# A change to a kernel

A Trainium2 kernel in raw Bass. Each change is traced through the code before it is run; then its result is given, and at the end why.

## The inputs

From the reference program:

~~~python
kernel_name = 'mk_seq_preln_d1_jaxref_r8_9fd931'
~~~

The reference program's inputs, by name, type and shape:

~~~text
L0_attn_x: float32 [16, 256, 128]
L0_attn_W_kv: float32 [128, 32]
L0_attn_g_kv: float32 [32]
L0_attn_W_kdec: float32 [32, 128]
L0_attn_W_vdec: float32 [32, 128]
L0_attn_W_q: float32 [128, 64]
L0_attn_W_qdec: float32 [64, 128]
L0_attn_W_krope: float32 [128, 512]
L0_attn_W_qrope: float32 [64, 512]
L0_attn_W_o: float32 [128, 128]
L0_ffn_phi_w: float32 [2048, 128]
L0_ffn_phi_b: float32 [2048]
L0_ffn_expert_w: float32 [64, 128, 128]
L0_ffn_expert_b: float32 [64, 128]
~~~

## The kernel

This version passes the check below. Parts that the changes do not touch are left out, as marked.

~~~python
import concourse.bass as bass
from concourse import mybir
from contextlib import ExitStack
F32 = mybir.dt.float32
F32R = mybir.dt.float32r
BF16 = mybir.dt.bfloat16
F16 = mybir.dt.float16
ALU = mybir.AluOpType
ACT = mybir.ActivationFunctionType
AX = mybir.AxisListType
BATCH, T, D = 16, 256, 128
HEADS, HD, ROPE = 16, 8, 32
QR, KVR = 64, 32
# ... lines 14 to 16 left out
NS = EXPERTS * SLOTS
HALF, HALF_E = NS // 2, EXPERTS // 2
TILES = BATCH * T // 128
# ... lines 20 to 23 left out
CHUNK = 512
STEPS = BATCH * T // CHUNK
NCH = NS // 128
def wait(eng, sem, value):
    if isinstance(value, int) and value <= 0:
        return
    eng.wait_ge(sem, value)
class Chain:
    def __init__(self, eng, sem):
        self.eng, self.sem, self.per, self.n, self.base = eng, sem, None, 0, 0
# ... lines 34 to 37 left out
    def link(self, ins, meanwhile=None):
# ... lines 39 to 45 left out
def layer_kernel(nc, x, w_qkv, w_k, w_q, w_kcv, w_qc, g_kv, w_o, phi_t, phi_b, exp_w, exp_b,
                 c_ident, c_rope, c_mask, c_ones, c_same, c_dshift, c_cshift, c_expert,
                 content_d, rope_d, max_d, out):
    with ExitStack() as stack:
        def sb(name, shape, dt=F32):
            return stack.enter_context(nc.sbuf_tensor(name, shape, dt))
        x2 = sb("x2", [128, TILES, D])
# ... lines 53 to 55 left out
        ident = sb("ident", [128, 128])
        raw = sb("raw", [128, NS])
# ... lines 58 to 66 left out
        mcT, yt, shift_c, same, mc = attention_and_dispatch(
            nc, stack, x, w_qkv, w_k, w_q, w_kcv, w_qc, g_kv, w_o, phi_t, phi_b, exp_w, exp_b,
            c_ident, c_rope, c_mask, c_same, c_dshift, c_cshift, c_expert, content_d, rope_d, x2,
            xn2, xT2h, xT2l, ident, raw, high, low, e, md, mdT, den, rden, even)
        combine(nc, x2, even, xT2h, xT2l, ident, raw, high, low, mcT, yt, shift_c, same, mc, out)
def attention_and_dispatch(nc, outer, x, w_qkv, w_k, w_q, w_kcv, w_qc, g_kv, w_o, phi_t, phi_b,
                           exp_w, exp_b, c_ident, c_rope, c_mask, c_same, c_dshift, c_cshift,
                           c_expert, content_d, rope_d, x2, xn2, xT2h, xT2l, ident, raw, high, low,
                           e, md, mdT, den_d, rden_d, even):
    with ExitStack() as stack, ExitStack() as first:
# ... lines 77 to 80 left out
        def sem(name):
            return stack.enter_context(nc.semaphore(name))
# ... lines 83 to 86 left out
        wkh, wkl, wqh, wql = high[:, 0:1024], low[:, 0:1024], high[:, 1024:], low[:, 1024:]
        gain = sb("gain", [128, 1])
        wqkv = sb("wqkv", [128, QR + KVR])
        wlh, wll = sb("wlh", [128, 2 * QR + KVR], F32R), sb("wll", [128, 2 * QR + KVR], F32R)
        wqch, wqcl = sb("wqch", [128, 128], F32R), sb("wqcl", [128, 128], F32R)
# ... lines 92 to 114 left out
        cf = sb("cf", [128, 2 * T])
        ch, cl = sb("ch", [128, 2 * T], F16), sb("cl", [128, 2 * T], F16)
        qs = [sb(f"qs{i}", [128, HEADS, T], F16) for i in range(2)]
        ks = [sb(f"ks{i}", [128, HEADS, T], F16) for i in range(2)]
# ... lines 119 to 139 left out
        thT = later("thT", [128, 2, 4, 128])
        st, mo = later("st_d", [128, 8, 6]), later("mo_d", [128, 8, 2])
        sv, power_d = later("sv_d", [128, 2, 8]), later("power_d", [128, 8])
        sr, nb_d = later("sr_d", [128, 2, 8]), later("nb_d", [128, 2, 8])
        score = pb("score", [128, 4, 512])
        sums = pb("sums", [128, 1024])
        acc, proj = sums[:, 0:512], sums[:, 512:1024]
        pre, post = pb("pre", [128, 512]), pb("post", [128, 512])
# ... lines 148 to 153 stand in the diff
        first_loaded, loaded, x_first = sem("first_loaded"), sem("weights_loaded"), sem("x_first")
# ... lines 155 to 160 stand in the diff
        c_set, weights_ready = sem("chain_setup"), sem("weights_ready")
        c_ln1, mom1, rstd1_ready, nb1_ready = (sem("chain_ln1"), sem("moments1"), sem("rstd1"),
                                               sem("nb1"))
        c_ln2, mom2, rstd2_ready, nb2_ready = (sem("chain_ln2"), sem("moments2"), sem("rstd2"),
                                               sem("nb2"))
        var_ready, var2_ready, skv_ready = sem("var_ready"), sem("var2_ready"), sem("skv_ready")
        xn_ready, xT_ps, xTh_ready, xTl_ready = (sem("xn_ready"), sem("xT_ps"), sem("xTh_ready"),
                                                 sem("xTl_ready"))
# ... lines 169 to 172 left out
        proj_done, proj_read = sem("proj_done"), sem("proj_read")
# ... lines 174 to 216 left out
            sem("x_ps"), sem("sx_ready"), sem("th_ready"), sem("th_ps"), sem("thT_ready"),
            sem("d_y_ps"), sem("d_y_ready"))
        xs = raw
        TILE_STEPS = 2 * TILES + 3
        WITH = [(LAST - 1, 2), (LAST - 1, 6), (LAST - 1, 7)] + [(LAST, s) for s in range(8)]
        def tile_at(k, s):
            return WITH.index((k, s)) if (k, s) in WITH else None
        def made(u, lag):
# ... lines 225 to 231 stand in the diff
                step(k, k % 2, {lead: 0 <= k + lead < BATCH for lead in range(-3, 4)})
        def weighed(s):
            return (-1, s + 2) if s < 6 else (0, s - 6)
        LATE = ()
        def unit_heads(u):
            for e in range(2):
                g = 2 * (u % 2) + e
                yield g, e, 8 * (u // 4) + 2 * g + (u // 2) % 2
        CONTENT = 4
        PHI_AT = [(BATCH - 2, 5), (BATCH - 2, 7), (BATCH - 1, 1), (BATCH - 1, 3)]
        def phi_chunk(k, s):
            return PHI_AT.index((k, s)) if (k, s) in PHI_AT else None
        CHUNKS = [(0, 0), (0, 1), (1, 0), (1, 1), None, (0, 2), (0, 3), (1, 2), (1, 3)]
        AT_SLOT = [(1, 5), (1, 6), (1, 7), (1, 8), (2, 0), (2, 1), (2, 2), (2, 3)]
        with nc.Block() as block:
# ... lines 247 to 258 stand in the diff
                    sp.dma_start(craw[64 * i:64 * i + 64, 0, :], w_qc).then_inc(loaded, 16)
                for half in range(2):
                    sp.dma_start(wo[64 * half:64 * half + 64, :],
                                 w_o.rearrange("(g e c) n -> e g c n", g=GROUPS, e=2)[half]
                                 ).then_inc(loaded, 16)
                sp.dma_start(x2[:, 4:10, :], x_v[:, 4:10, :]).then_inc(x_rest, 16)
                sp.dma_start(x2[:, 10:, :], x_v[:, 10:, :]).then_inc(x_rest, 16)
                def step(k, par, has):
# ... lines 267 to 270 left out
                    def send(p, half, side, buf, part, sent):
                        sp.dma_start(rope_at(p, side, part)[half].rearrange("r g n -> g r n"),
                                     buf[:, :]).then_inc(sent, 16)
                    def send_hi(b, p, half, side):
                        wait(sp, rope_hi, 4 * b + 2 * half + side + 1)
                        send(p, half, side, rh[side], 0, hi_out[side])
                    def send_lo(b, p, half, side):
                        wait(sp, rope_lo, 4 * b + 2 * half + side + 1)
                        send(p, half, side, rl[side], 1, lo_out[side])
                    def fetch(b, p, half):
                        heads = slice(8 * half, 8 * half + 8)
                        arrived = stack_in[half][p]
                        for side, dst, rows in ((0, ks[p], ((0, 64), (32,))),
                                                (1, qs[p], ((0, 32), (64,)))):
                            for part, out_done in ((0, hi_out), (1, lo_out)):
                                wait(sp, out_done[side], 16 * (2 * b + half + 1))
                                src = rope_at(p, side, part)[half]
                                for r in rows[part]:
                                    sp.dma_start(dst[r:r + 32, heads, :].rearrange(
                                                     "p h t -> p (h t)"),
                                                 src.rearrange("r g n -> r (g n)")
                                                 ).then_inc(arrived, 16)
                        wait(sp, content_out, 32 * (b + 1))
                        for side, dst, parts in ((0, ks[p], (0, 1, 0)), (1, qs[p], (0, 0, 1))):
                            for i, part in enumerate(parts):
                                src = content_d[p, part].rearrange("p n -> (p n)").rearrange(
                                        "(s e d n) -> s e d n", s=2, e=2, d=HD)[1 - side, half]
                                sp.dma_start(dst[96 + 8 * i:104 + 8 * i, heads, :].rearrange(
                                                 "p h t -> p (h t)"),
                                             src).then_inc(arrived, 16)
                    if has[1]:
                        send_lo(k + 1, nxt, 0, 0)
                        send_hi(k + 1, nxt, 0, 1)
                        wait(sp, content_lo, k + 2)
                        for part, buf in ((0, ch), (1, cl)):
                            sp.dma_start(content_d[nxt, part].rearrange("p n -> (p n)").rearrange(
# ... lines 307 to 310 left out
                        if k == -1:
                            sp.wait_ge(filled, 2)
                            sp.wait_ge(filled_late, 2)
                        wait(sp, st_done, 8 * (k - 1) + 4)
# ... lines 315 to 317 left out
                    if has[1]:
                        send_hi(k + 1, nxt, 1, 1)
                        send_lo(k + 1, nxt, 1, 1)
                        wait(sp, st_done, 8 * k)
# ... lines 322 to 324 left out
                    if k == 0:
                        sp.wait_ge(weights_ready, 1)
                        sp.dma_start(raw[:, :], phi_t).then_inc(phi_in, 16)
                        sp.dma_start(bias[:, :], phi_b.unsqueeze(0)).then_inc(phi_in, 16)
                    if k == BATCH:
                        sp.wait_ge(phi_ps, 4)
                        sp.dma_start(raw[0:ROWS, HALF:], c_dshift).then_inc(shift_in, 16)
                steps(step)
                sp.wait_ge(xT2l_ready, BATCH)
                sp.dma_start(same[:, :], c_same).then_inc(c_in, 16)
                sp.dma_start(rawc[:, :], c_cshift).then_inc(c_in, 16)
                sp.dma_start(ew[:, :, :], exp_w.rearrange("n d h -> d n h")).then_inc(ew_in, 16)
                by_place = exp_b.rearrange("(c i) h -> i c h", i=4)
                for i in range(4):
                    sp.dma_start(eb[32 * i:32 * i + 32, :, :], by_place[i].unsqueeze(0)
                                 .broadcast_to([32, NCH, D])).then_inc(eb_in, 16)
                sp.wait_ge(shift_in, 16)
            @block.gpsimd
            def _(pool):
# ... lines 344 to 349 left out
                for n, (place, value) in enumerate(fills):
                    pool.memset(place, value).then_inc(zeroed, 1)
                    pool.wait_ge(zeroed, n + 1)
# ... lines 353 to 361 left out
                def step(k, par, has):
                    def inverse_root(dst, src, ready, done, turn):
                        wait(pool, ready, turn)
                        pool.tensor_tensor(dst[:, :], src[:, :], power[:, :],
# ... lines 366 to 376 left out
                    def add(b, side, half):
                        turn = 4 * b + 2 * half + side
                        wait(pool, proj_read, 9 * b + (5 * half + 2 * side + 2))
# ... lines 380 to 383 left out
                    def rest(b, side, half):
# ... lines 385 to 387 left out
                        pool.tensor_tensor(rl[side][:, :], rot[side][:, :], rh[side][:, :],
                                           ALU.subtract).then_inc(rope_lo, 1)
                    if k == -2:
                        pool.wait_ge(cast, 3)
                        pool.memset(differ[0:1, 0:127], -1.0).then_inc(zeroed, 1)
                        pool.memset(pairs(ks[1]), MINUS_ONES).then_inc(filled_late, 1)
                        pool.memset(pairs(qs[1]), 0.0).then_inc(filled_late, 1)
                        pool.wait_ge(filled_late, 2)
                    for s in range(8):
# ... lines 397 to 411 left out
                        if s == 1 and has[1]:
                            wait(pool, content_hi, k + 2)
                            wait(pool, content_out, 32 * (k + 1))
                            pool.tensor_tensor(cl[:, :], cf[:, :], ch[:, :],
                                               ALU.subtract).then_inc(content_lo, 1)
# ... lines 417 to 432 left out
                for u in range(len(WITH), TILE_STEPS):
                    tile(u)
                for half in range(2):
                    pool.wait_ge(sv_ready, half + 1)
                    pool.tensor_tensor(sr[:, half, :], sv[:, half, :], power_d[:, :],
                                       ALU.pow).then_inc(sr_ready, 1)
            @block.scalar
# ... lines 440 to 458 stand in the diff
                    for i in range(2):
                        act.activation(mask[:, i, :], maskf[:, :], ACT.Copy).then_inc(cast, 1)
                def tile(u):
                    if u == 0:
                        act.wait_ge(shift_in, 16)
                        act.activation(shift, raw[0:ROWS, HALF:], ACT.Copy).then_inc(d_cast, 1)
                    if made(u, 1):
# ... lines 466 to 468 left out
                        act.activation(mdT[:, b, :], turn_md, ACT.Copy).then_inc(mdT_ready, 1)
# ... lines 470 to 473 left out
                        if u > TILES:
                            t = u - 1 - TILES
                            act.wait_ge(mc_ps, t + 1)
                            act.activation(mcT[:, 128 * t:128 * t + 128], turn_mc,
                                           ACT.Copy).then_inc(mcT_ready, 1)
                def step(k, par, has):
# ... lines 480 to 489 left out
                    def rotary_hi(b, side, half):
# ... lines 491 to 493 left out
                        act.activation(rh[side][:, :], rot[side][:, :],
                                       ACT.Copy).then_inc(rope_hi, 1)
                    def maxima_out(b, p, half):
# ... lines 497 to 499 left out
                        act.activation(mT[half][:, :], max_at[half][:, :],
                                       ACT.Copy).then_inc(mT_ready, 1)
                        wait(act, mT_ready, turn + 1)
                        act.dma_start(qs[p][120:121, 8 * half:8 * half + 8, :],
                                      mT[half][:, :]).then_inc(m_in, 16)
                    def normalise(dst, b, scale, shift, ready, done):
                        wait(act, ready, b + 1)
                        for i in range(2):
                            ins = act.activation(dst(i), x2[:, 2 * b + i, :], ACT.Identity,
                                                 bias=shift[:, i:i + 1], scale=scale[:, i:i + 1])
                        ins.then_inc(done, 1)
                    for s in range(8):
                        if s == 4 and has[0]:
                            maxima_out(k, par, 0)
# ... lines 514 to 520 stand in the diff
                            act.activation(accs[:, :], acc[:, :], ACT.Copy).then_inc(accs_ready, 1)
                        exps(s)
                        if s == 0 and has[-1]:
                            maxima_out(k - 1, 1 - par, 1)
                        if s == 0 and has[1]:
                            wait(act, proj_read, 9 * (k + 1) + CONTENT + 1)
                            wait(act, content_out, 32 * (k + 1))
                            act.activation(ch[:, :], cf[:, :], ACT.Copy).then_inc(content_hi, 1)
                        if s == slot(k, 0) and has[-2]:
                            wait(act, oT_ps, k - 1)
                            wait(act, y_ps, k - 2)
                            act.activation(outT[:, :], post[:, 0:T],
                                           ACT.Copy).then_inc(outT_ready, 1)
                        if s == 0 and has[1]:
                            rotary_hi(k + 1, 1, 0)
                        if s == 1 and has[2]:
# ... lines 537 to 539 left out
                            act.activation(xTh[:, :], pre[:, 0:T], ACT.Copy).then_inc(xTh_ready, 1)
                        if k == -2 and s == 1:
                            prepare()
                        if s == 3 and has[1]:
                            rotary_hi(k + 1, 0, 1)
                        if s == 3 and has[2]:
                            wait(act, lat_ps, k + 3)
                            wait(act, proj_done, 9 * (k + 1))
                            act.activation(lq[par][:, :], pre[:, T:2 * T],
                                           ACT.Copy).then_inc(qh_ready, 1)
# ... lines 550 to 557 left out
                        if s == 5 and has[2]:
# ... lines 559 to 561 left out
                            for i in range(2):
                                ins = act.activation(
                                    kvn[:, i], lat[:, KVR * i:KVR * i + KVR].unsqueeze(1)
                                    .broadcast_to([128, 4, KVR]), ACT.Copy,
# ... lines 566 to 569 left out
                        if s == 6 and has[2]:
                            wait(act, kvT_ps, k + 3)
                            wait(act, v_ps, k + 1)
                            act.activation(lkv[par][:, :], pre[:, 0:T],
                                           ACT.Copy).then_inc(kvh_ready, 1)
                        if s == slot(k, 6) and has[-2]:
                            wait(act, xT2_ps, k - 1)
                            act.activation(xT2h[:, T * (k - 2):T * (k - 1)], post[:, 0:T],
                                           ACT.Copy).then_inc(xT2h_ready, 1)
                        if s == 7 and has[1]:
                            wait(act, v_ps, k + 2)
                            wait(act, pv_done, 4 * k)
                            for c in range(2):
                                ins = act.activation(
                                    vp[1 - par][:, :, c, :, 16 * c:16 * c + 8],
                                    pre[:, T:].rearrange("p (i c h d) -> p i c h d", i=2, c=2,
                                                         h=8)[:, :, c], ACT.Copy)
                            ins.then_inc(v_ready, 1)
                        if s == 7 and has[2]:
                            rotary_hi(k + 2, 0, 0)
                        j = phi_chunk(k, s)
                        if j is not None:
                            act.wait_ge(phi_ps, j + 1)
                            act.activation(high[:, 512 * j:512 * j + 512], proj[:, :],
                                           ACT.Copy).then_inc(high_ready, 1)
# ... lines 595 to 600 stand in the diff
                steps(step)
                for u in range(len(WITH), TILE_STEPS):
                    tile(u)
                act.wait_ge(c_in, 32)
                act.activation(shift_c[:, :], rawc[:, :], ACT.Copy).then_inc(shift_cast, 1)
                def tanh(g):
                    half = g // 2
                    act.wait_ge(sx_ready, half + 1)
# ... lines 609 to 615 left out
                def turned(g):
                    act.wait_ge(th_ps, g + 1)
                    wait(act, d_y_ps, g - 1)
                    act.activation(thT[:, g % 2].rearrange("p i t -> p (i t)"),
                                   turned_bank(g), ACT.Copy).then_inc(thT_ready, 1)
# ... lines 621 to 631 left out
                    exp0(c)
                tanh(2)
                exp0(4)
                tanh(3)
                turned(2)
                exp0(5)
                turned(3)
                for c in range(6, NCH):
# ... lines 640 to 648 stand in the diff
                                                             e=2, c=2)
                        dst = cgain[:, part, :].rearrange(
                            "p (e d g c) -> p e d g c" if part == 0 else "p (c e g d) -> p c e g d",
                            e=2, g=GROUPS, c=2)
                        for c in range(2):
                            at = (slice(None),) * 4 + (c,) if part == 0 else (slice(None), c)
                            ins = dve.tensor_scalar(dst[at], src[at], gain[:, 0:1],
                                                    float(KVR) ** 0.5, ALU.mult, ALU.mult)
                    setup.link(ins)
                    setup.link(dve.tensor_copy(wkcv[:, :, :], cgain[:, :, :]))
# ... lines 659 to 673 stand in the diff
                        if made(u, 2):
                            dve.wait_ge(den_sum, u - 1)
                            wait(dve, scaled, u - 3)
                            dve.reciprocal(rden_d[:, u % 2, :], den_d[:, :]).then_inc(e_sums, 1)
                    if made(u, 0):
                        lg = logits_of(u)
                        dve.wait_ge(lg_done, u + 1)
                        wait(dve, md_ps, u)
# ... lines 682 to 731 left out
                def step(k, par, has):
# ... lines 733 to 744 left out
                                              mx[:, half, 2, :], ALU.max).then_inc(mx_ready, 1)
                    def rotate(s):
                        lead, m = AT_SLOT[s]
                        if not has[lead]:
                            return
                        b, (side, c) = k + lead, CHUNKS[m]
                        wait(dve, proj_done, 9 * b + m + 1)
# ... lines 752 to 758 stand in the diff
                            ins = dve.bn_stats(stats[:, i, :], x2[:, 2 * b + i, :])
                        ins.then_inc(chain, 1)
                    def moments_of(b, stats, chain, moments, passed, var, done):
                        wait(dve, chain, b + 1)
                        for i in range(2):
                            ins = dve.bn_aggr(moments[:, i, :], stats[:, i, :])
                        ins.then_inc(passed, 1)
# ... lines 766 to 772 left out
                    for s in range(8):
# ... lines 774 to 786 left out
                        if s == 0 and has[0]:
                            maxima(s)
                        if s == 3 and has[-2]:
                            moments_of(k - 2, stats2, c_ln2, moments2, mom2, var2, var2_ready)
                        rotate(s)
                        if s == 1 and has[2]:
                            wait(dve, xTh_ready, k + 3)
# ... lines 794 to 801 stand in the diff
                            dve.tensor_tensor(x2[:, at, :], post[:, T:].rearrange(
                                                  "p (i d) -> p i d", i=2), x2[:, at, :],
                                              ALU.add).then_inc(x2_ready, 1)
                            wait(dve, x2_ready, k - 1)
                            stats_of(k - 2, stats2, c_ln2)
                        if s == 3 and has[2]:
                            wait(dve, qh_ready, k + 3)
                            wait(dve, ssum_ready, k + 3)
                            dve.tensor_tensor(lq[par][64:128, :], pre[64:128, T:2 * T],
                                              lq[par][64:128, :].bitcast(F32),
# ... lines 812 to 817 stand in the diff
                            if k + 3 < 2:
                                dve.wait_ge(x_first, 16)
                            else:
                                dve.wait_ge(x_rest, 32)
                            stats_of(k + 3, stats, c_ln1)
                            moments_of(k + 3, stats, c_ln1, moments, mom1, var, var_ready)
                        if s == 6 and has[2]:
                            wait(dve, kvh_ready, k + 3)
                            dve.tensor_tensor(lkv[par][64:128, :], pre[64:128, 0:T],
                                              lkv[par][64:128, :].bitcast(F32),
                                              ALU.subtract).then_inc(kvl_ready, 1)
                        if s == slot(k, 6) and has[-2]:
                            wait(dve, xT2h_ready, k - 1)
                            at = slice(T * (k - 2), T * (k - 1))
                            dve.tensor_tensor(xT2l[:, at], post[:, 0:T], xT2h[:, at].bitcast(F32),
                                              ALU.subtract).then_inc(xT2l_ready, 1)
                        if s == 7 and has[3]:
                            shift_of(nb, moments, rstd, rstd1_ready, k + 4, nb1_ready)
                        j = phi_chunk(k, s)
                        if j is not None:
                            dve.wait_ge(high_ready, j + 1)
                            at = slice(512 * j, 512 * j + 512)
                            dve.tensor_tensor(low[:, at], proj[:, :], high[:, at].bitcast(F32),
                                              ALU.subtract).then_inc(low_ready, 1)
                        u = tile_at(k, s)
# ... lines 843 to 854 stand in the diff
                slot_moments(1)
                dve.wait_ge(eb_in, 64)
                def by_slot(g):
                    dve.wait_ge(d_y_ps, g + 1)
                    dve.tensor_tensor(yt[:, 4 * g:4 * g + 4, :],
                                      sums[:, 512 * (g % 2):512 * (g % 2) + 512].rearrange(
                                          "p (i h) -> p i h", i=4), eb[:, 4 * g:4 * g + 4, :],
                                      ALU.add).then_inc(d_y_ready, 1)
                def add0(c):
                    dve.wait_ge(exp0_done, c + 1)
                    wait(dve, added0, c - 1)
                    first = even[0][:, 0, :] if c == 1 else raw[:, 0:512]
                    dve.tensor_tensor(raw[:, 0:512], first, even[c // 4][:, c % 4, :],
# ... lines 868 to 878 left out
            def _(pe):
                def slots(half):
                    pe.wait_ge(xs_ready, half + 1)
                    pe.wait_ge(e_done, 2 * TILES - 1 + half)
                    for i in range(8):
                        c = 8 * half + i
                        ins = pe.transpose(logits_of(half)[:, 128 * i:128 * i + 128],
                                           xs[:, 128 * c:128 * c + 128], ident[:, :])
                    ins.then_inc(x_ps, 1)
                def tile(u):
                    t, rnd = u % TILES, u // TILES
                    if made(u, 1):
# ... lines 891 to 895 left out
                        pe.transpose(turn_md, md[:, :], ident[:, :]).then_inc(md_ps, 1)
# ... lines 897 to 939 left out
                        ins.then_inc(summed, 1)
                    if u > TILES and made(u, 1):
                        v = u - 1 - TILES
                        pe.wait_ge(mcm_ready, v + 1)
                        wait(pe, mcT_ready, v)
                        if v == 0:
                            pe.wait_ge(xT2l_ready, BATCH)
# ... lines 947 to 953 stand in the diff
                            wait(pe, ql_ready, b + 1)
                        q = lq[p][:, :]
                        if m == CONTENT:
                            wait(pe, kvl_ready, b + 1)
                            parts = (((wqch[:, :], q), (wqcl[:, :], q)),
                                     ((wkcv[:, 0, :], lkv[p][:, :]),))
                        else:
                            side, c = CHUNKS[m]
                            parts = []
                            for a in range(2):
                                w = slice(256 * c + 128 * a, 256 * c + 128 * a + 128)
                                if side == 0:
                                    parts.append(((wkh[:, w], xTh[:, :]), (wkh[:, w], xTl[:, :]),
                                                  (wkl[:, w], xTh[:, :])))
                                else:
# ... lines 969 to 975 stand in the diff
                        lead, u = weighed(s)
                        if not has[lead]:
                            return
                        b, p = k + lead, (par + lead) % 2
                        wait(pe, exp_done, 8 * b + u)
                        if u % 4 == 0:
                            wait(pe, m_in, 16 * (2 * b + u // 4 + 1))
                        for g, e, h in unit_heads(u):
                            for i, j in ((0, 0), (0, 1), (1, 1)):
                                at = 128 * PLACES[e][i, j]
                                ins = pe.matmul(score[:, e, at:at + 128],
                                                ks[p][:, h, 128 * i:128 * i + 128],
                                                qs[p][:, h, 128 * j:128 * j + 128],
                                                start=True, stop=True)
                        ins.then_inc(st_done, 1)
                    def queries_by_keys(s):
# ... lines 992 to 994 left out
                        for g, e, h in unit_heads(s):
# ... lines 996 to 999 left out
                            for i, j, at in ((0, 0, 0), (1, 1, 128), (1, 0, 256)):
                                ins = pe.matmul(bank[:, at:at + 128],
                                                qs[par][0:120, h, 128 * i:128 * i + 128],
                                                ks[par][0:120, h, 128 * j:128 * j + 128],
                                                start=False, stop=True, skip_group_check=True)
                        ins.then_inc(rows_done, 1)
                    def weigh(quarter):
                        half, c = quarter // 2, quarter % 2
                        wait(pe, masked, 8 * (k - 1) + 2 * quarter + 2)
                        for i, q in ((0, 0), (0, 1), (1, 1)):
                            for g in range(GROUPS):
                                at = 128 * PLACES[g % 2][i, q]
                                to = T * half + 128 * q
                                ins = pe.matmul(acc[32 * g:32 * g + 32, to:to + 128],
# ... lines 1014 to 1027 left out
                            ins = pe.transpose(max_at[half][:, 128 * i:128 * i + 128],
                                               mx[:, half, i, :], ident16[:, :])
                        ins.then_inc(mT_ps, 1)
                    def turn_two(dst, src, done):
                        for i in range(2):
                            ins = pe.transpose(dst[:, 128 * i:128 * i + 128], src(i), ident[:, :])
                        ins.then_inc(done, 1)
                    def next_chunk(s):
# ... lines 1036 to 1043 stand in the diff
                        if u is not None:
                            tile(u)
                        if has[0]:
                            queries_by_keys(s)
                        if s == 0 and has[-1]:
                            turn_maxima(k - 1, 1)
# ... lines 1050 to 1055 stand in the diff
                        if s == 1 and has[2]:
                            wait(pe, xn_ready, k + 3)
                            wait(pe, kvl_ready, k + 2)
                            wait(pe, v_ready, k + 1)
                            wait(pe, mT_ready, 2 * k)
                            turn_two(pre[:, 0:T], lambda i: xn[:, i, :], xT_ps)
                        if s == 6 and has[2]:
                            wait(pe, kvn_ready, k + 3)
# ... lines 1064 to 1091 left out
                        if s == 2 and has[2]:
                            wait(pe, xTl_ready, k + 3)
                            wait(pe, v_ready, k + 1)
                            if k == -2:
                                pe.wait_ge(latents_ready, 1)
                            passes = ((wlh, xTh), (wlh, xTl), (wll, xTh))
                            for n, (w, moving) in enumerate(passes):
                                ins = pe.matmul(pre[:, T:2 * T], w[:, 0:2 * QR], moving[:, :],
                                                start=(n == 0), stop=(n == 2))
                            wait(pe, kvn_ready, k + 2)
                            for i in range(2):
                                for n, (w, rows) in enumerate(passes):
                                    ins = pe.matmul(lat[:, KVR * i:KVR * i + KVR],
                                                    rows[:, 128 * i:128 * i + 128],
                                                    w[:, 2 * QR:], start=(n == 0), stop=(n == 2))
# ... lines 1107 to 1116 left out
                        if s == 7 and has[-1]:
# ... lines 1118 to 1121 left out
                            for i in range(2):
                                for half in range(2):
                                    at = T * half + 128 * i
                                    to = T * i + 128 * half
                                    ins = pe.transpose(post[:, to:to + 128], accs[:, at:at + 128],
                                                       ident[:, :])
                            ins.then_inc(o_ps, 1)
                        j = phi_chunk(k, s)
                        if j is not None:
                            pe.wait_ge(phi_in, 32)
                            pe.wait_ge(proj_read, 9 * BATCH)
                            wait(pe, low_ready, j)
                            at = slice(512 * j, 512 * j + 512)
                            pe.matmul(proj[:, :], differ[:, :], raw[:, at], start=True, stop=False)
                            pe.matmul(proj[:, :], last[:, :], bias[:, at], start=False,
# ... lines 1137 to 1142 left out
                def turn(g):
                    pe.wait_ge(th_ready, g + 1)
                    wait(pe, thT_ready, g - 1)
                    for i in range(4):
                        ins = pe.transpose(turned_bank(g)[:, 128 * i:128 * i + 128],
                                           th[:, 4 * g + i, :], ident[:, :])
# ... lines 1149 to 1197 left out
def combine(nc, x2, even, xT2h, xT2l, ident, raw, phT_h, phT_l, mcT, yt, shift, same, mc, out):
    with ExitStack() as stack:
# ... lines 1200 to 1203 left out
        def sem(name):
            return stack.enter_context(nc.semaphore(name))
        odd = sb("ec", [128, NCH, CHUNK])
        e = [even, [odd[:, 4 * j:4 * j + 4, :] for j in range(4)]]
        esum, rden, yT = (raw[:, CHUNK * i:CHUNK * i + CHUNK] for i in range(3))
        acc = sb("acc_c", [128, 4, CHUNK])
        FROM, TO = 8, 14
        hi, lo = (sb(f"ec_{n}", [128, TO - FROM, CHUNK], F32R) for n in ("hi", "lo"))
# ... lines 1212 to 1239 left out
        with nc.Block() as block:
            @block.sync
            def _(sp):
                def step(q, par, make, use, end):
                    if end:
                        sp.wait_ge(res_ready, q - 1)
                        sp.dma_start(out_v[:, 4 * (q - 2):4 * (q - 1), :],
                                     res[:, par]).then_inc(stored[par], 16)
                steps(step)
                for i in range(2):
                    sp.wait_ge(stored[i], 16 * STEPS // 2)
            @block.scalar
            def _(act):
                def step(q, par, make, use, end):
                    if end:
                        act.wait_ge(y_ps, q - 1)
                        wait(act, t_ps, q - 2)
                        act.activation(yT[:, :], yps[:, :], ACT.Copy).then_inc(yT_ready, 1)
                    def rounded(j):
                        act.wait_ge(scaled, 4 * (q - 1) + place(q, j))
                        act.activation(hi[:, place_of(j), :], e[1 - par][j][:, divided(j), :],
                                       ACT.Copy).then_inc(hi_ready, 1)
# ... lines 1262 to 1270 left out
                act.activation(yt_h[:, :, :], yt[:, FROM:TO, :], ACT.Copy).then_inc(yth_ready, 1)
                steps(step)
            @block.vector
            def _(dve):
                def step(q, par, make, use, end):
                    def gather(j):
# ... lines 1277 to 1280 left out
                        else:
                            dve.wait_ge(added, 4 * (q - 1) + j - 1)
                            first = acc[:, :, :]
                        dve.tensor_tensor(acc[:, :, :], first, e[par][j],
                                          ALU.add).then_inc(added, 1)
                    def fold():
                        dve.wait_ge(added, 4 * (q - 1) + 3)
                        dve.tensor_tensor(acc[:, 0:2, :], acc[:, 0:2, :], acc[:, 2:4, :],
# ... lines 1289 to 1291 left out
                        dve.tensor_tensor(esum[:, :], acc[:, 0, :], acc[:, 1, :],
# ... lines 1293 to 1298 left out
                    def rest(j):
                        dve.wait_ge(hi_ready, 2 * (q - 1) + j - 1)
                        dve.tensor_tensor(lo[:, place_of(j), :], e[1 - par][j][:, divided(j), :],
                                          hi[:, place_of(j), :].bitcast(F32),
                                          ALU.subtract).then_inc(rest_ready, 1)
# ... lines 1304 to 1315 left out
                    if end:
                        dve.wait_ge(t_ps, q - 1)
                        wait(dve, stored[par], 16 * (q // 2 - 1))
                        dve.tensor_tensor(res[:, par], tps[:, :]
                                          .rearrange("p (i d) -> p i d", i=4),
                                          x2[:, 4 * (q - 2):4 * (q - 1), :],
# ... lines 1322 to 1340 left out
                dve.tensor_tensor(yt_l[:, :, :], yt[:, FROM:TO, :], yt_h[:, :, :].bitcast(F32),
                                  ALU.subtract).then_inc(ytl_ready, 1)
                steps(step)
            @block.tensor
            def _(pe):
                def step(q, par, make, use, end):
# ... lines 1347 to 1363 left out
                    def weigh(j):
                        first, two = 4 * j, 4 * j
                        if split(q) and j >= 2:
# ... lines 1367 to 1370 left out
                            for c in range(first, two):
                                d = c - FROM
                                pe.matmul(yps[:, :], yt_h[:, d, :], hi[:, d, :],
                                          start=False, stop=False)
                                pe.matmul(yps[:, :], yt_h[:, d, :], lo[:, d, :],
                                          start=False, stop=False)
                                ins = pe.matmul(yps[:, :], yt_l[:, d, :], hi[:, d, :],
# ... lines 1378 to 1395 left out
                    if end:
# ... lines 1397 to 1399 left out
                        for i in range(4):
                            ins = pe.transpose(tps[:, 128 * i:128 * i + 128],
                                               yT[:, 128 * i:128 * i + 128], ident[:, :])
# ... lines 1403 to 1413 left out
def kernel(**inputs):
# ... lines 1415 to 1438 left out
    arrays = {
        "x": a["L0_attn_x"],
        "w_qkv": np.concatenate([a["L0_attn_W_q"], a["L0_attn_W_kv"]], axis=1),
        "w_k": rotary_columns(a["L0_attn_W_krope"]),
        "w_q": rotary_columns(a["L0_attn_W_qrope"]),
        "w_kcv": np.stack([a["L0_attn_W_kdec"], a["L0_attn_W_vdec"]], axis=1),
        "w_qc": a["L0_attn_W_qdec"],
        "g_kv": a["L0_attn_g_kv"].reshape(KVR, 1),
# ... lines 1447 to 1451 left out
        "c_ident": np.eye(128, dtype=np.float32),
# ... lines 1453 to 1459 left out
    content_d = nc.dram_tensor("content_d", (2, 2, 128, 2 * T), F16, kind="Internal").ap()
# ... lines 1461 to 1466 left out
~~~

## The check

Each version is built for the chip and then run in the instruction-level simulator with its race detector on. The run must end, and the outputs must be finite and agree with the reference within bounds. A version can fail by a data race, a semaphore race, a deadlock, NaN or inf, wrong values, a read of memory that it has not written, or a refusal by the build. The simulator fills memory that was never written with NaN and refuses most reads of bytes that still belong to an earlier tile.

## Change 1, to the kernel above

~~~diff
--- before.py
+++ after.py
@@ -148,6 +148,9 @@
         content_raw = craw[:, 0, :].rearrange("p (g e c d) -> p e d g c", g=GROUPS, e=2, c=2)
         def content_order(tile):
             return tile[:, :].rearrange("p (e d g c) -> p e d g c", e=2, d=HD, g=GROUPS)
+        AHEAD = 13
+        def proj_of(n):
+            return acc if n < AHEAD and n % 2 else proj
         lat = pre[:, 0:2 * KVR]
         max_at = [post[0:8, 0:128].bitcast(F16), pre[0:8, 0:128].bitcast(F16)]
         latents_cast, latents_ready = sem("latents_cast"), sem("latents_ready")
@@ -155,6 +158,8 @@
         x_rest, few_loaded = sem("x_rest"), sem("few_loaded")
         zeroed, filled, cast = sem("zeroed"), sem("stacks_filled"), sem("weights_cast")
         filled_late = sem("late_stacks_filled")
+        wk_in, wk_cast, wk_ready = sem("wk_in"), sem("wk_cast"), sem("wk_ready")
+        wq_in, wq_cast, wq_ready = sem("wq_in"), sem("wq_cast"), sem("wq_ready")
         MINUS_ONES = -0.007857322692871094
         def pairs(stack):
             return stack[96:128, :, :].rearrange("p h t -> p (h t)").bitcast(F32)
@@ -225,7 +230,7 @@
             return 0 <= u - lag < 2 * TILES
         def slot(k, s):
             return s + 1 if (k, s) >= WITH[1] else s
-        LOADS = 9
+        LOADS = 6
         STACKED = 16 * 12
         def steps(step):
             for k in range(FIRST, LAST + 1):
@@ -247,12 +252,12 @@
             @block.sync
             def _(sp):
                 x_v = x.rearrange("b (i p) d -> p (b i) d", p=128)
-                for dst, src in ((ident[:, :], c_ident), (wqkv[:, :], w_qkv)):
+                sp.dma_start(x2[:, 0:4, :], x_v[:, 0:4, :]).then_inc(x_first, 16)
+                for dst, src in ((wqkv[:, :], w_qkv), (ident[:, :], c_ident)):
                     sp.dma_start(dst, src).then_inc(first_loaded, 16)
-                sp.dma_start(x2[:, 0:4, :], x_v[:, 0:4, :]).then_inc(x_first, 16)
-                sp.dma_start(raw[:, 0:1024], w_k).then_inc(loaded, 16)
+                sp.dma_start(raw[:, 0:1024], w_k).then_inc(wk_in, 16)
                 for i in range(2):
-                    sp.dma_start(raw[64 * i:64 * i + 64, 1024:], w_q).then_inc(loaded, 16)
+                    sp.dma_start(raw[64 * i:64 * i + 64, 1024:], w_q).then_inc(wq_in, 16)
                 for dst, src in ((rope[:, :, :], c_rope), (maskf[:, :], c_mask)):
                     sp.dma_start(dst, src).then_inc(loaded, 16)
                 for i in range(2):
@@ -440,19 +445,19 @@
             def _(act):
                 for i in range(4):
                     act.dma_start(craw[32 * i:32 * i + 32, 1:3, :], w_kcv).then_inc(few_loaded, 16)
+                for i in range(4):
+                    act.dma_start(gain[32 * i:32 * i + 32, :], g_kv).then_inc(few_loaded, 16)
                 act.wait_ge(first_loaded, 32)
                 act.activation(wlh[:, 0:QR], wqkv[:, 0:QR], ACT.Copy)
                 act.activation(wlh[:, QR:], wqkv[:, :], ACT.Copy).then_inc(latents_cast, 1)
-                for i in range(4):
-                    act.dma_start(gain[32 * i:32 * i + 32, :], g_kv).then_inc(few_loaded, 16)
                 def prepare():
+                    act.wait_ge(wq_in, 32)
+                    act.activation(wqh, raw[:, 1024:], ACT.Copy).then_inc(wq_cast, 1)
                     act.activation(ident16[:, :], ident[:, :], ACT.Copy).then_inc(cast, 1)
                     act.activation(identb[:, :], ident[:, :], ACT.Copy).then_inc(cast, 1)
                     act.wait_ge(zeroed, 6)
                     act.activation(differ[:, 0:127], ident[:, 1:128], ACT.Copy).then_inc(cast, 1)
                     act.wait_ge(loaded, 16 * LOADS)
-                    act.activation(wkh, raw[:, 0:1024], ACT.Copy).then_inc(cast, 1)
-                    act.activation(wqh, raw[:, 1024:], ACT.Copy).then_inc(cast, 1)
                     for c in range(2):
                         act.activation(content_order(wqch)[:, :, :, :, c],
                                        content_raw[:, :, :, :, c], ACT.Copy).then_inc(cast, 1)
@@ -514,7 +519,8 @@
                         if s == 0 and has[1]:
                             wait(act, proj_done, 9 * (k + 1) + CONTENT + 1)
                             wait(act, content_lo, k + 1)
-                            act.activation(cf[:, :], proj[:, :], ACT.Copy).then_inc(proj_read, 1)
+                            act.activation(cf[:, :], proj_of(9 * (k + 1) + CONTENT),
+                                           ACT.Copy).then_inc(proj_read, 1)
                         if s == 7 and has[-1]:
                             wait(act, pv_done, 4 * k)
                             wait(act, o_ps, k - 1)
@@ -595,6 +601,9 @@
                         if s == 7 and has[3]:
                             wait(act, xT_ps, k + 3)
                             normalise(lambda i: xn[:, i, :], k + 3, rstd, nb, nb1_ready, xn_ready)
+                        if s == 7 and k == -3:
+                            act.wait_ge(wk_in, 16)
+                            act.activation(wkh, raw[:, 0:1024], ACT.Copy).then_inc(wk_cast, 1)
                         u = tile_at(k, s)
                         if u is not None:
                             tile(u)
@@ -640,9 +649,8 @@
                     exp0(c)
             @block.vector
             def _(dve):
-                def prepare():
+                def keys_content():
                     setup = Chain(dve, c_set)
-                    dve.wait_ge(loaded, 16 * LOADS)
                     dve.wait_ge(few_loaded, 16 * 8)
                     for part, order in ((0, "p e d g c"), (1, "p c e g d")):
                         src = craw[:, 1 + part, :].rearrange("p (g e c d) -> " + order, g=GROUPS,
@@ -659,15 +667,30 @@
                     for r in (32, 96):
                         dve.tensor_tensor(wkcv[r:r + 32, :, :], cgain[r:r + 32, :, :],
                                           wkcv[r:r + 32, :, :].bitcast(F32), ALU.subtract)
-                    dve.wait_ge(cast, 9)
+                def rotary_weights():
+                    dve.wait_ge(wk_cast, 1)
+                    dve.tensor_tensor(wkl, raw[:, 0:1024], wkh.bitcast(F32),
+                                      ALU.subtract).then_inc(wk_ready, 1)
+                    dve.wait_ge(wq_cast, 1)
+                    dve.tensor_tensor(wql, raw[:, 1024:], wqh.bitcast(F32),
+                                      ALU.subtract).then_inc(wq_ready, 1)
+                def queries_content():
+                    dve.wait_ge(loaded, 16 * LOADS)
+                    dve.wait_ge(cast, 7)
                     for c in range(2):
-                        dve.tensor_tensor(content_order(wqcl)[:, :, :, :, c],
-                                          content_raw[:, :, :, :, c],
-                                          content_order(wqch)[:, :, :, :, c].bitcast(F32),
-                                          ALU.subtract)
-                    for lo, whole, hi in ((wkl, raw[:, 0:1024], wkh), (wql, raw[:, 1024:], wqh)):
-                        ins = dve.tensor_tensor(lo, whole, hi.bitcast(F32), ALU.subtract)
+                        ins = dve.tensor_tensor(content_order(wqcl)[:, :, :, :, c],
+                                                content_raw[:, :, :, :, c],
+                                                content_order(wqch)[:, :, :, :, c].bitcast(F32),
+                                                ALU.subtract)
                     ins.then_inc(weights_ready, 1)
+                    dve.wait_ge(weights_ready, 1)
+                dve.memset(pairs(ks[0]), MINUS_ONES).then_inc(filled, 1)
+                dve.memset(pairs(qs[0]), 0.0).then_inc(filled, 1)
+                dve.wait_ge(latents_cast, 1)
+                dve.tensor_tensor(wll[:, 0:QR], wqkv[:, 0:QR], wlh[:, 0:QR].bitcast(F32),
+                                  ALU.subtract)
+                dve.tensor_tensor(wll[:, QR:], wqkv[:, :], wlh[:, QR:].bitcast(F32),
+                                  ALU.subtract).then_inc(latents_ready, 1)
                 def tile(u):
                     t, rnd = u % TILES, u // TILES
                     def reciprocal():
@@ -752,7 +775,7 @@
                         if c % 2 == 0:
                             wait(dve, rope_sum, 4 * b + 2 * (c // 2) + side - 1)
                         dve.tensor_tensor(prod[side][:, c % 2],
-                                          proj[:, :].rearrange("p (a t) -> p a t", a=2),
+                                          proj_of(9 * b + m).rearrange("p (a t) -> p a t", a=2),
                                           rope[:, :, :], ALU.mult).then_inc(proj_read, 1)
                     def stats_of(b, stats, chain):
                         for i in range(2):
@@ -794,8 +817,7 @@
                             dve.tensor_tensor(xTl[:, :], pre[:, 0:T], xTh[:, :].bitcast(F32),
                                               ALU.subtract).then_inc(xTl_ready, 1)
                         if k == -2 and s == 1:
-                            dve.memset(pairs(qs[0]), 0.0).then_inc(filled, 1)
-                            prepare()
+                            rotary_weights()
                         if s == 2 and has[-2]:
                             wait(dve, y_ps, k - 1)
                             at = slice(2 * (k - 2), 2 * (k - 1))
@@ -812,6 +834,8 @@
                                               ALU.subtract).then_inc(ql_ready, 1)
                             dve.tensor_scalar(skv[:, :], ssum[:, :], float(KVR * RMS_EPS), None,
                                               ALU.add).then_inc(skv_ready, 1)
+                        if s == 3 and k == -2:
+                            queries_content()
                         if s == slot(k, 3) and has[-2]:
                             shift_of(nb2, moments2, rstd2, rstd2_ready, k - 1, nb2_ready)
                         if s == 5 and has[3]:
@@ -843,12 +867,7 @@
                         if u is not None:
                             tile(u)
                     if k == -3:
-                        dve.memset(pairs(ks[0]), MINUS_ONES).then_inc(filled, 1)
-                    dve.wait_ge(latents_cast, 1)
-                    dve.tensor_tensor(wll[:, 0:QR], wqkv[:, 0:QR], wlh[:, 0:QR].bitcast(F32),
-                                      ALU.subtract)
-                    dve.tensor_tensor(wll[:, QR:], wqkv[:, :], wlh[:, QR:].bitcast(F32),
-                                      ALU.subtract).then_inc(latents_ready, 1)
+                        keys_content()
                 steps(step)
                 for u in range(len(WITH), TILE_STEPS):
                     tile(u)
@@ -947,7 +966,8 @@
                         pe.transpose(turn_mc, mcm[:, v % 2, :], ident[:, :]).then_inc(mc_ps, 1)
                 def step(k, par, has):
                     def project(b, p, m):
-                        wait(pe, proj_read, 9 * b + m)
+                        n = 9 * b + m
+                        wait(pe, proj_read, n - 1 if n < AHEAD else n)
                         if m == 0:
                             wait(pe, xTl_ready, b + 1)
                         if m == 2:
@@ -969,7 +989,7 @@
                                     parts.append(((wqh[:, w], q), (wql[:, w], q)))
                         for a, passes in enumerate(parts):
                             for i, (w, moving) in enumerate(passes):
-                                ins = pe.matmul(proj[:, T * a:T * a + T], w, moving,
+                                ins = pe.matmul(proj_of(n)[:, T * a:T * a + T], w, moving,
                                                 start=(i == 0), stop=(i == len(passes) - 1))
                         ins.then_inc(proj_done, 1)
                     def keys_by_queries(s):
@@ -1036,8 +1056,9 @@
                         lead, m = AT_SLOT[s]
                         if has[lead]:
                             if (k, s) == (-2, 4):
-                                pe.wait_ge(zeroed, 14)
-                                pe.wait_ge(weights_ready, 1)
+                                pe.wait_ge(wk_ready, 1)
+                            if (k, s) == (-2, 6):
+                                pe.wait_ge(wq_ready, 1)
                             project(k + lead, (par + lead) % 2, m)
                     for s in range(8):
                         u = tile_at(k, s)
@@ -1050,6 +1071,9 @@
                         if s == 4 and has[0]:
                             turn_maxima(k, 0)
                         if s == 0 and has[1]:
+                            if k == -1:
+                                pe.wait_ge(zeroed, 14)
+                                pe.wait_ge(weights_ready, 1)
                             project(k + 1, 1 - par, CONTENT)
                         if s not in LATE:
                             keys_by_queries(s)
~~~

### Trace

1. The hunks, in order.
- Names: `AHEAD = 13`; `proj_of(n)` gives `acc` (sums columns 0:512) for odd n below 13, otherwise `proj` (512:1024).
- Semaphores: `wk_in/wk_cast/wk_ready` and `wq_in/wq_cast/wq_ready`.
- `LOADS` goes from 9 to 6.
- SP: x2 loads first, `wqkv` precedes `ident`, and `w_k`, `w_q` signal `wk_in`, `wq_in`.
- ACT: the gain DMAs are issued earlier; the `wqh` cast heads `prepare`; the `wkh` cast moves to k=-3, s=7; `cf` reads `proj_of(9*(k+1)+CONTENT)`.
- DVE: `prepare` splits into `keys_content`, `rotary_weights` and `queries_content`; the pair memsets and the `wll` work move to the front; `rotate` reads `proj_of(9 * b + m)`.
- PE: `project` waits `proj_read` at n-1 for n<13 and writes `proj_of(n)`; the weight waits move to (-2,4), (-2,6) and before CONTENT at k=-1.

2. Do the load counts agree? `loaded` keeps rope and maskf (2), craw halves (2) and wo halves (2), so 6×16=96. `wk_in` reaches 16 and `wq_in` 32. `first_loaded` still totals 32, and `few_loaded` 8×16. All waits name full totals, so the DMAs have landed.

3. Does `cast` reach 7? ident16, identb and differ give 3, `wqch` gives 2, mask gives 2. Total 7. Pool's `cast >= 3` still follows `differ`, third in ACT's order.

4. Could the split preparation deadlock? ACT casts `wkh` at k=-3, s=7, then `wqh` at the head of `prepare` (k=-2, s=1). DVE enters `rotary_weights` at k=-2, s=1, needing those two casts only. `queries_content` at s=3 needs `cast` 7, which ACT gives at s=1 from `zeroed` 6 and `loaded`. PE needs `wk_ready` at s=4 and `wq_ready` at s=6, both produced earlier. No cycle in the printed lines.

5. Who covers the reads that lost a wait? Rope is read first by `rotate(4)` at k=-2, after DVE's `loaded` wait in `queries_content` at s=3. m=0 and m=1 use `wkh/wkl`, under `wk_ready`; m=2 uses `wqh/wql`, under `wq_ready` at slot 6. m=4 uses `wqch/wqcl/wkcv`, under `pe.wait_ge(weights_ready, 1)` at k=-1. The phi_t load over `raw` waits `weights_ready`; the wkl and wql subtractions stand earlier on DVE's FIFO and signal their own semaphores, on which PE waits. These moves hold.

6. Does `acc` meet its attention use? The last odd n below 13 is 11 (batch 1, m=2), projected at k=-1, s=6. `weigh` first has a positive batch at k=1, and project(13) at k=0 waits `proj_read` 13, when every earlier read is counted. The end of the alternation is sound.

7. The alternation itself, with real numbers. n=0..3 are projected at k=-2, s=4..7, into proj, acc, proj, acc. Project(1) waits 0, project(2) waits 1, project(3) waits 2. All their readers are DVE `rotate` calls, so counts 1..3 name the reads 0..2 in order.

8. n=4 is CONTENT, in `proj`, at k=-1, s=0. Its reader is ACT: `act.activation(cf[:, :], proj_of(9 * (k + 1) + CONTENT), ACT.Copy).then_inc(proj_read, 1)`. n=5 goes to `acc`, with DVE as reader. Project(5) waits `proj_read` 4. Could the ACT read of n=4 stand in for DVE's read of n=3? Before that read ACT runs `normalise` for batch 1 at k=-2, s=7, which waits `nb1_ready` 2. DVE gives that in `shift_of` at s=7, behind `rotate(7)`, the read of n=3. The Trainium skill's PSUM page calls the VectorE queue strict FIFO, though it also warns elsewhere that queue order does not make data visible. This pair is at least tied across engines by that chain.

9. Now the next pair: must the ACT read of n=4 precede DVE's read of n=5? Project(5) is released at count 4, by reads 0..3, so it no longer waits for n=4's read. DVE's `rotate(0)` at k=-1 waits `proj_done` at 9*0+5+1=6, and, since CHUNKS[5] is (0, 2), `rope_sum` at 4*0+2*1+0-1=1. `rope_sum` 1 follows Pool's `add` of half 0, side 0, which needs `proj_read` 2 only. None of these depends on the `cf` copy. Both increments, ACT's for n=4 and DVE's for n=5, can therefore carry `proj_read` from 4 to 5.

10. Which waits ask for 5? First, project(6) waits n-1=5 and writes `proj`, which holds n=4. If DVE has finished n=5 while ACT is still copying n=4, the set {0,1,2,3,5} meets the wait and PE overwrites the bank under the copy. Second, ACT's own `wait(act, proj_read, 9 * (k + 1) + CONTENT + 1)` waits 5 before `ch` reads `cf`. It was meant to certify that the `cf` copy finished; DVE's increment can meet it instead.

11. Does another line order the two? In the earlier code project(5) waited `proj_read` 5, forcing n=4's read before n=5 existed. PE's `turn_two` at s=1 waits `xn_ready` 2, which ACT gives at k=-2, before the `cf` copy. `xTl_ready` 2 at s=2 would follow the copy through `xTh_ready`, but stands a slot later than project(6). The call of `next_chunk` and some PE lines are left out, so their waits are unseen; on the printed lines nothing closes it. Even a PE wait ahead of project(6) would leave ACT's `ch` wait open.

12. Later trips: project(7) waits 6 and rewrites `acc`; any six of the reads without n=4 include n=5, since DVE reads in order. From n=13 the wait is n again, so batches after 0 restore the strict alternation. Batch 1's CONTENT is n=13, outside the window. The danger to data is confined to n=4, 5 and 6.

13. Weighing: preparation, counts and `acc`'s reuse hold. The lookahead crosses a reader change, ACT at n=4 and DVE at n=5, on a shared counter. The waits for 5 can be met by either engine's increment on any schedule, so the forecast is a semaphore race on `proj_read`. The PSUM overwrite and the early `cf` read are its possible data-race consequences and rank second.

Verdict before the run: it fails with a semaphore race (chance of passing: 12 in 100).

### Result

The version failed with a semaphore race.

~~~text
SemaphoreRace: DVE (I-3901) increments semaphore 144:proj_read from 5 to 6 and is not ordered after Activation (I-1958)'s wait for it >= 5, which can be met by Activation (I-1956) (incremented it to 5) and also by this update: on hardware the wait may pass after either.
~~~

## Trying a fix

Steps 9 and 10 found this fault. Activation I-1956 is the `cf` copy (4 to 5), I-1958 waits for 5, and DVE I-3901, the read of n=5, takes `proj_read` from 5 to 6. `project(5)` must again wait for 5, which orders both waiters; the other lookahead stays.

~~~diff
--- before.py
+++ after.py
@@ -968,5 +968,6 @@
                     def project(b, p, m):
                         n = 9 * b + m
-                        wait(pe, proj_read, n - 1 if n < AHEAD else n)
+                        ahead = n < AHEAD and n != CONTENT + 1
+                        wait(pe, proj_read, n - 1 if ahead else n)
                         if m == 0:
                             wait(pe, xTl_ready, b + 1)
~~~

DVE's read of n=5 needs `proj_done` 6, so it now follows PE's wait for 5 and with it the `cf` copy. The waits for 5 on ACT and before `project(6)` then count reads 0 to 4 only. The copy needs `proj_done` 5 from `project(4)`, as before the change, so no cycle is expected. The order of reads 3 and 4 rests on `nb1_ready`, and a fault in the moved preparation may have been hidden; both risks look modest. Chance of passing: 85 in 100.

The patched version passed the check.

The run confirms that a wait for 5 in `project(5)` removes the reported race; the patched version was not run on a chip. It is a cure, and gives up the lookahead at n=5 only. Reads 3 and 4 keep their order through `nb1_ready`, set in the left-out body of `shift_of`. A separate semaphore for the `cf` copy would mend the wait before `ch`, but `project(6)` would then need a wait of its own.

## Why change 1 failed

The rule comes from the message and from how a wait for at least a count works: an increment that the wait did not count is safe when it is ordered after the wait, or after the increments that the wait counted. DVE's increment for n=5 was ordered after neither. The original `wait(pe, proj_read, 9 * b + m)` gave the second order.

By the code a chip can be harmed (not run): `ch` may read `cf` early, and project(6) may overwrite `proj` under the copy. The Trainium skill's PSUM page says that such a bank collision raises an error and that colliding reads mostly return wrong data.

The trace in hindsight. The forecast was right, and by the right cause; steps 9 and 10 decided it. Step 6 has one slip: "first has a positive batch at k=1". The `8 * (k - 1)` in `weigh` makes that batch 0; the conclusion on `acc` does not depend on it. Step 12 has another: batch 1's n=9 to 12 are still below 13 and wait n-1, so the strict order returns at n=13 and not with batch 1. All their reads are DVE's, so no reader changes there.

Step 8 rests on the body of `shift_of`, which is left out, and step 11 allows for unseen PE waits. The result settles the `ch` wait. The overwrite at project(6) was not reported separately. The patched version does not have it: project(5) waits for 5, so reads 0 to 4 are complete before project(6).

To carry over. When a wait on a counter that more than one engine raises is loosened, check each place where the raising engine changes, and ask whether a remaining wait can be met by a later increment of another engine that is ordered neither after the wait nor after the increments that it counts.
